# A change to a kernel

A Trainium2 kernel in raw Bass. Each change is traced through the code before it is run; then its result is given, and at the end why.

## The inputs

The reference program's inputs, by name, type and shape:

~~~text
L0_attn_x: float32 [4, 1024, 256]
L0_attn_Wq: float32 [256, 1024]
L0_attn_Wk: float32 [256, 1024]
L0_attn_Wv: float32 [256, 1024]
L0_attn_W_pre_th: float32 [16, 16]
L0_attn_W_post_th: float32 [16, 16]
L0_attn_mem_k: float32 [16, 4, 64]
L0_attn_mem_v: float32 [16, 4, 64]
L0_attn_head_scale_params: float32 [1, 16, 1, 1]
L0_attn_Wg: float32 [256, 1024]
L0_attn_bg: float32 [1024]
L0_attn_Wo: float32 [1024, 256]
L0_ffn_W_fc: float32 [1024, 256]
L0_ffn_ln_w: float32 [1024]
L0_ffn_ln_b: float32 [1024]
L0_ffn_W_proj: float32 [256, 1024]
~~~

## The kernel

This version passes the check below. Parts that the changes do not touch are left out, as marked.

~~~python
import math
import numpy as np
import concourse.bass as bass
import concourse.mybir as mybir
from contextlib import ExitStack
B, N, DIM = 4, 1024, 256
H, DH = 16, 64
MEM, TOPK = 4, 64
HID = 1024
P = 128
DC = DIM // P
FC = HID // P
HP = H // 2
# ... lines 14 to 17 left out
IB = N // P
R8 = P // H
TPB = P // R8
TPH = TPB // 2
JW = MEM + N
# ... lines 23 to 29 left out
DRING = 2
RING = 6
FAST_IB = 2
DAMP = (0.95, 0.65)
SMALL = 2.0 ** -50
# ... lines 35 to 37 left out
def width(ib):
    return MEM + P * (ib + 1)
def pieces(n):
    k = -(-n // 512)
    cuts = [n * i // k for i in range(k + 1)]
    return list(zip(cuts[:-1], cuts[1:]))
# ... lines 44 to 84 left out
def build(nc, x, Wq, Wk, Wv, pre_th, post_th, mem_kT, mem_v, hs_col, Wg, bg_col, Wo, WfcT, lnw_col, lnb_col, WpT,
# ... lines 86 to 96 left out
    with ExitStack() as top:
        def sb(name, shape):
            return top.enter_context(nc.sbuf_tensor(name, shape, F32))
        ps = [top.enter_context(nc.psum_tensor(f"bank{i}", [P, 512], F32)) for i in range(8)]
        ident = sb("ident", [P, P])
        ones = sb("ones", [P, P])
        eps = sb("eps", [P, 1])
        mkT = sb("mkT", [P, HP * MEM])
        with ExitStack() as ctx:
            ffn_w = ctx.enter_context(nc.sbuf_tensor("ffn_w1", [P, FFN_W], F32))
# ... lines 107 to 112 left out
        with ExitStack() as ctx:
            ffn_w = ctx.enter_context(nc.sbuf_tensor("ffn_w2", [P, FFN_W], F32))
# ... lines 115 to 120 left out
def weights_setup(nc, ps, ident, blocks, ones, ffn_w, wd, eps, ident_c, blocks_c, WfcT, WpT, lnw_col, lnb_col):
    Wfc, Wp, Bsum, Csum = ffn_views(ffn_w)
    with ExitStack() as ctx:
# ... lines 124 to 135 left out
        s = semaphores(nc, ctx, "w", dict(load=1, asum=1, ones=1, tot=1, link=1, wp=1, sums=1, done=1, kept=1))
# ... lines 137 to 157 left out
        def _(pe):
            pe.wait_ge(s["ones"], 1)
            pe.wait_ge(s["asum"], 2)
            nc.tensor.matmul(ps[0][:, 0:2], ones[:], asum[:], start=True, stop=True).then_inc(s["tot"], 1)
# ... lines 162 to 164 left out
            for c in range(FC):
                last = nc.tensor.matmul(ps[2][:, 0:DIM], ones[:], wb[:, c, :], start=(c == 0), stop=(c == FC - 1))
            last.then_inc(s["sums"], 1)
        @block.vector
        def _(dve):
# ... lines 170 to 176 left out
            nc.vector.memset(ones[:], 1.0).then_inc(s["ones"], 1)
# ... lines 178 to 188 left out
            for c in range(FC):
                nc.vector.tensor_scalar(wb[:, c, :], tern[:, c * DIM:(c + 1) * DIM], lnb[:, c:c + 1], None, ALU.mult)
                last = nc.vector.tensor_scalar(Wp[:, c, 0:DIM], tern[:, c * DIM:(c + 1) * DIM], lnw[:, c:c + 1], None,
                                               ALU.mult)
            last.then_inc(s["wp"], 2)
            dve.wait_ge(s["sums"], 1)
            nc.vector.tensor_copy(Bsum, ps[1][:, 0:DIM]).then_inc(s["done"], 1)
            nc.vector.tensor_copy(Csum, ps[2][:, 0:DIM]).then_inc(s["done"], 1)
def token_stage(nc, consts, tag, src, dst, qkv=None, wd=None):
    ps, ident, ones, ffn_w, eps = consts
    Wfc, Wp, Bsum, Csum = ffn_views(ffn_w)
    with ExitStack() as ctx:
# ... lines 201 to 271 left out
        def _(pe):
# ... lines 273 to 278 left out
            with pe.Fori(0, B) as b:
                for u in range(U):
                    n = u
                    def turn(k):
                        pe.wait_ge(s["xn"], (n * LNS + k + 1) * TT)
                        for c in range(DC):
                            for t in range(TT):
                                last = nc.tensor.transpose(ps[c][:, t * P:(t + 1) * P],
                                                           xn[:, t, c * P:(c + 1) * P], ident[:])
                        last.then_inc(s["tr"], 1)
                        pe.wait_ge(s["xnT"], (n * LNS + k + 1) * DC)
                    turn(0)
                    for h in range(FC):
                        if h >= 2:
                            pe.wait_ge(s["gelu"], n * FC + h - 1)
                        for c in range(DC):
                            last = nc.tensor.matmul(ps[2 + h % 2][:], Wfc[:, c, h * P:(h + 1) * P], xnT[:, c, :],
                                                    start=(c == 0), stop=(c == DC - 1))
                        last.then_inc(s["hid"], 1)
                    pe.wait_ge(s["gelu"], (n + 1) * FC)
                    pe.wait_ge(s["sq"], (n + 1) * FC)
                    for t in range(TT):
                        for h in range(FC):
                            nc.tensor.matmul(ps[4 + t][:, 0:DIM + 1], gT[:, h, t * P:(t + 1) * P], Wp[:, h, :],
                                             start=(h == 0), stop=(h == FC - 1))
                        for h in range(FC):
                            last = nc.tensor.matmul(ps[4 + t][:, DIM + 1:DIM + 2], g2T[:, h, t * P:(t + 1) * P],
                                                    ones[:, 0:1], start=(h == 0), stop=(h == FC - 1))
                        last.then_inc(s["out"], 1)
# ... lines 308 to 310 left out
                    for c in range(QC + 1):
                        if c < QC:
                            if c >= 2:
                                pe.wait_ge(s["qk"], n * QC + c - 1)
                            for k in range(DC):
                                last = nc.tensor.matmul(ps[c % 2][:],
                                                        W4[:, c // HP, k, (c % HP) * P:(c % HP + 1) * P],
                                                        xnT[:, k, :], start=(k == 0), stop=(k == DC - 1))
                            last.then_inc(s["proj"], 1)
# ... lines 320 to 325 left out
                    for c in range(HP):
                        if c >= 2:
                            pe.wait_ge(s["sig"], n * HP + c - 1)
                        for k in range(DC):
                            last = nc.tensor.matmul(ps[4 + c % 2][:], W4[:, 3, k, c * P:(c + 1) * P], xnT[:, k, :],
                                                    start=(k == 0), stop=(k == DC - 1))
                        last.then_inc(s["gate"], 1)
                    for c in range(VC):
# ... lines 334 to 336 left out
                        for k in range(DC):
                            last = nc.tensor.matmul(ps[6 + c % 2][:], xnT[:, k, t * P:(t + 1) * P],
                                                    W4[:, 2, k, h * 512:(h + 1) * 512], start=(k == 0),
                                                    stop=(k == DC - 1))
                        last.then_inc(s["val"], 1)
# ... lines 342 to 344 left out
        def _(act):
            if qkv:
                act.wait_ge(s["w_in"], 112)
                nc.scalar.activation(msq[:], mraw[:], ACT.Square).then_inc(s["memk"], 1)
                act.wait_ge(s["memk"], 2)
                nc.scalar.activation(mrt[:], ps[3][:, 0:HP * MEM], ACT.Sqrt).then_inc(s["memk"], 1)
            with act.Fori(0, B) as b:
                for u in range(U):
                    n = u
                    def norm(k):
# ... lines 355 to 358 left out
                        for c in range(DC):
                            nc.scalar.activation(xnT[:, c, :], ps[c][:], ACT.Copy).then_inc(s["xnT"], 1)
# ... lines 361 to 365 left out
                    nc.scalar.activation(f["hstd"][:], f["nv"][:], ACT.Sqrt, bias=eps[:, 0:1],
                                         scale=-1.0).then_inc(s["hstd"], 1)
# ... lines 368 to 370 left out
                    for c in range(QC + 1):
                        if c < QC:
# ... lines 373 to 375 left out
                            nc.scalar.activation(sq[:, c % 2, :], ps[c % 2][:], ACT.Square).then_inc(s["square"], 1)
# ... lines 377 to 390 left out
        def _(pool):
            with pool.Fori(0, B) as b:
                for u in range(U):
                    n = u
                    for h in range(FC):
                        pool.wait_ge(s["gelu"], n * FC + h + 1)
                        nc.gpsimd.tensor_tensor(g2T[:, h, :], gT[:, h, :], gT[:, h, :], ALU.mult).then_inc(s["sq"], 1)
                    if not qkv:
                        continue
                    for c in range(HP):
# ... lines 401 to 403 left out
                        nc.gpsimd.tensor_scalar(gs[:, c % 2, :], sg[:, c % 2, :], hs[:, c:c + 1], None,
                                                ALU.mult).then_inc(s["gs"], 1)
# ... lines 406 to 409 left out
        def _(dve):
# ... lines 411 to 417 left out
            if qkv:
# ... lines 419 to 423 left out
                nc.vector.tensor_tensor(mkT[:], mraw[:], msq[:], ALU.mult)
            with dve.Fori(0, B) as b:
                for u in range(U):
                    n = u
                    def norm(k):
# ... lines 429 to 434 left out
                        for t in range(TT):
                            nc.vector.tensor_scalar(xn[:, t, :], X[:, u, t, :], f["mv"][:, t, 0:1],
                                                    f["rstd"][:, t:t + 1], ALU.subtract, ALU.mult).then_inc(s["xn"], 1)
                    dve.wait_ge(s["x_in"][u], 16)
                    norm(0)
                    for t in range(TT):
                        dve.wait_ge(s["out"], n * TT + t + 1)
                        link(nc.vector.tensor_scalar(f["st"][:, t, :], ps[4 + t][:, DIM:DIM + 2], 1.0 / HID, None,
                                                     ALU.mult))
                    link(nc.vector.tensor_scalar(f["nmu"][:], f["st"][:, :, 0], -1.0, None, ALU.mult))
                    link(nc.vector.tensor_tensor(f["nv"][:], f["st"][:, :, 0], f["st"][:, :, 0], ALU.mult))
                    nc.vector.tensor_tensor(f["nv"][:], f["nv"][:], f["st"][:, :, 1],
                                            ALU.subtract).then_inc(s["hstat"], 1)
                    dve.wait_ge(s["hstd"], n + 1)
                    link(nc.vector.reciprocal(f["hrstd"][:], f["hstd"][:]))
                    for t in range(TT):
                        link(nc.vector.scalar_tensor_tensor(out=f["t1"][:, t], in0=Bsum, scalar=f["nmu"][:, t:t + 1],
                                                            in1=ps[4 + t][:, 0:DIM], op0=ALU.mult, op1=ALU.add))
                        link(nc.vector.scalar_tensor_tensor(out=f["t2"][:, t], in0=f["t1"][:, t],
                                                            scalar=f["hrstd"][:, t:t + 1], in1=Csum,
                                                            op0=ALU.mult, op1=ALU.add))
                        nc.vector.scalar_tensor_tensor(out=X[:, u, t], in0=f["t2"][:, t], scalar=0.5,
                                                       in1=X[:, u, t], op0=ALU.mult, op1=ALU.add).then_inc(s["res"], 1)
                    dve.wait_ge(s["res"], (n + 1) * TT)
                    if qkv:
                        norm(1)
                        for c in range(QC):
# ... lines 462 to 466 left out
                            nc.vector.scalar_tensor_tensor(out=qn[:, c % 2, :], in0=ps[c % 2][:],
                                                           scalar=QK_SCALE if c < HP else 1.0, in1=ri[:, c % 2, :],
                                                           op0=ALU.mult, op1=ALU.mult).then_inc(s["qk"], 1)
# ... lines 470 to 476 left out
                        dve.wait_ge(s["v_st"][0], 16 * (n + 1) * (VC // 2))
                        dve.wait_ge(s["v_st"][1], 16 * (n + 1) * (VC // 2))
                end_round(s, dve, b)
def attention(nc, ps, mkT, ones, qd, kd, gd, vd, x1d, x2d, sd, pre_th, post_th, mem_v, Wo_d, delta_c, mask_c,
              guess_c):
    S = IB * TPB
    MPC = [len(pieces(width(s // TPB))) for s in range(S)]
# ... lines 484 to 489 stand in the diff
    FAST = FAST_IB * TPB
    SQ = [(i - FAST + 1 if i >= FAST and k == 0 else 0) for i in range(S) for k in range(MPC[i])]
    TWO = IB // 2 - 1
    ATO = [(TWO + 1) * (hb % 2) if hb // 2 < TWO else 0 for hb in range(2 * IB)]
    with ExitStack() as ctx:
        def sb(name, shape, dt=F32):
            return ctx.enter_context(nc.sbuf_tensor(name, shape, dt))
        kT = sb("kT", [P, HP, JW])
        V = sb("V", [P, IB, INNER])
# ... lines 499 to 501 left out
        Sn = sb("Sn", [P, SNR, JW])
        Sg = sb("Sg", [P, DRING, JW])
        D = sb("D", [P, RING, JW])
        SG = sb("SG", [P, 2, JW])
        W = sb("W", [P, 2, JW])
        junk = sb("junk", [P, JW], mybir.dt.bfloat16)
        E = sb("E", [P, 2, JW])
        AT = sb("AT", [P, IB + 1, H, P // 2])
        UT = sb("UT", [P, HP, P])
        Wo = sb("Wo", [P, HP, DIM])
        x1 = sb("x1", [P, 2, DIM])
        x2 = sb("x2", [P, 2, DIM])
        delta = sb("delta", [P, P])
        wrep = sb("wrep", [P, 2, H])
        kpre = sb("kpre", [P, H, R8])
        kpost = sb("kpost", [P, H, R8])
        kr = sb("kr", [P, 2, H * R8])
        mask = sb("mask", [P, 2 * P - R8])
        top8 = sb("top8", [P, TOPK])
        guess = sb("guess", [P, 2, IB * TPB])
        iota8 = sb("iota8", [P, 8])
        half = sb("half", [P, 1])
        rmax = sb("rmax", [P, RING])
        nmax = sb("nmax", [P, RING])
        sums = sb("sums", [P, RING, 2])
        mom = sb("mom", [P, 6])
        slope = sb("slope", [P, RING])
        nt = sb("nt", [P, RING, 3])
        cnt = sb("cnt", [P, RING, 3])
        upd = sb("upd", [P, 2])
        w = sb("w", [P, RING, 5])
        m8 = sb("m8", [P, RING, 8])
        pick = sb("pick", [P, RING])
        vk = sb("vk", [P, RING])
        bad = sb("bad", [P, RING, 4])
        flag = sb("flag", [1, 2], mybir.dt.int32)
        rs = sb("rs", [P, 2])
        ri = sb("rinv", [P, 2])
        s = semaphores(nc, ctx, "t", dict(c_in=1, kpre=1, konst=1, k_in=IB, v_in=IB, q_in=2, g_in=1, mem_k=1, s_ps=1, s_sb=1,
                                    s_st=SNR, sg_in=DRING, mixed=1, d_raw=1, d_ok=1, rmax=1, nm=1, exp=1, sums=1, nt0=1, nt1=1, nt2=1,
                                    cnt1=1, cnt2=1, cnt3=1, prep=1, v=1, pick=1, vk=1, bad=1, any=1, flag=1, prob=1,
                                    link=1, general=1, chain=1,
                                    rinv=1, kr=1, post=1, at=1, av=1, ut=1, y=1, x_in=2, x_ok=1,
# ... lines 545 to 547 left out
        def _(sp):
# ... lines 549 to 551 left out
            sp.dma_start(Wo[:], Wo_d.rearrange("(c p) n -> p c n", p=P)).then_inc(s["c_in"], 16)
            sp.dma_start(vm[:], mem_v).then_inc(s["c_in"], 16)
            for i, th in enumerate((pre_th, post_th)):
                for g in range(H):
                    sp.dma_start(wrep[g * R8:(g + 1) * R8, i, :],
                                 th[g:g + 1, :].broadcast_to([R8, H])).then_inc(s["c_in"], 16)
            with sp.Fori(0, B) as b:
                def keys(ib):
                    r = slice(ib * P, (ib + 1) * P)
                    sp.dma_start(kT[:, :, MEM + ib * P:MEM + (ib + 1) * P], kd[b, :, :, r]).then_inc(s["k_in"][ib], 16)
                    if ib >= 2:
                        sp.wait_ge(s["s_ps"], HCUM[H * (ib - 1)])
                    sp.dma_start(qT[:, ib % 2], qd[b, :, :, r]).then_inc(s["q_in"][ib % 2], 16)
                def late(ib):
# ... lines 566 to 570 left out
                    if ib >= 2:
                        sp.wait_ge(s["x_ok"], ib - 1)
                    sp.dma_start(x1[:, ib % 2], x1d[b, r, :]).then_inc(s["x_in"][ib % 2], 16)
                def store(ib, h):
                    k = ib * H + h
                    n = width(ib)
                    sp.wait_ge(s["s_sb"], HCUM[k + 1])
                    sp.dma_start(sd[ib % 2, h, :, 0:n], Sn[:, k % SNR, 0:n]).then_inc(s["s_st"][k % SNR], 16)
                def load(i):
                    ib, t = i // TPB, i % TPB
                    n = width(ib)
                    if t == 0:
                        for v in range(SNR):
                            sp.wait_ge(s["s_st"][v], 16 * (H * (ib + 1) // SNR))
# ... lines 585 to 587 left out
                                 sd[ib % 2, :, t * R8:(t + 1) * R8, 0:n]).then_inc(s["sg_in"][i % DRING], 16)
                keys(0)
                for h in range(H):
                    store(0, h)
                keys(1)
                late(0)
                for i in range(DRING):
# ... lines 595 to 603 stand in the diff
                        sp.wait_ge(s["x_ok"], ib)
                        sp.dma_start(x2d[b, (ib - 1) * P:ib * P, :],
                                     x2[:, (ib - 1) % 2]).then_inc(s["x_st"][(ib - 1) % 2], 16)
                    if t == 8 and ib + 2 < IB:
                        keys(ib + 2)
                    if t == 8 and ib >= 1:
                        late(ib)
                sp.wait_ge(s["x_ok"], IB)
                sp.dma_start(x2d[b, (IB - 1) * P:IB * P, :],
                             x2[:, (IB - 1) % 2]).then_inc(s["x_st"][(IB - 1) % 2], 16)
                for v in range(2):
                    sp.wait_ge(s["x_st"][v], 16 * IB // 2)
                end_round(s, sp, b, leader=True)
        @block.tensor
        def _(pe):
            pe.wait_ge(s["c_in"], 16 * (5 + 2 * H))
            pe.wait_ge(s["kpre"], 2)
            with pe.Fori(0, B) as b:
                def scores(ib, h):
                    k = ib * H + h
                    if h == 0:
                        pe.wait_ge(s["k_in"][ib], 16)
                        if ib == 0:
                            pe.wait_ge(s["mem_k"], 1)
                        pe.wait_ge(s["q_in"][ib % 2], 16 * (ib // 2 + 1))
                    lo = DH * (h % 2)
                    for i, (c0, c1) in enumerate(pieces(width(ib))):
                        m = HCUM[k] + i
                        if m >= 2:
                            pe.wait_ge(s["s_sb"], m - 1)
                        nc.tensor.matmul(ps[m % 2][:, 0:c1 - c0], qT[lo:lo + DH, ib % 2, h // 2, :],
                                         kT[lo:lo + DH, h // 2, c0:c1], start=True, stop=True).then_inc(s["s_ps"], 1)
                def mix(i, rest):
                    if not rest:
                        pe.wait_ge(s["sg_in"][i % DRING], 16 * (i // DRING + 1))
                    for k, (c0, c1) in enumerate(pieces(width(i // TPB))):
                        if (k >= 2) != rest:
                            continue
                        m = MCUM[i] + k
                        if m >= 2:
                            pe.wait_ge(s["d_raw"], m - 1)
                        if m >= 2 and SQ[m - 2] > 0:
                            pe.wait_ge(s["sums"], SQ[m - 2])
                        nc.tensor.matmul(ps[2 + m % 2][:, 0:c1 - c0], kpre[:].rearrange("p h r -> p (h r)"),
                                         Sg[:, i % DRING, c0:c1], start=True, stop=True).then_inc(s["mixed"], 1)
                def post(i):
                    ib = i // TPB
                    pe.wait_ge(s["prob"], i + 1)
# ... lines 652 to 661 stand in the diff
                            for c in range(4 * (g - 1), min(4 * g, ib + 1)):
                                last = nc.tensor.matmul(bank[:, (c % 4) * P:(c % 4 + 1) * P],
# ... lines 664 to 676 stand in the diff
                    ib = hb // 2
                    pe.wait_ge(s["at"], PCUM[(hb + 1) * TPH])
                    if hb % 2 == 0:
# ... lines 680 to 685 stand in the diff
                        for c in range(ib + 1):
                            nc.tensor.matmul(dst, V[:, c, h * DH:(h + 1) * DH], AT[:, c + ATO[hb], h, :],
                                             start=(c == 0), stop=False)
                        last = nc.tensor.matmul(dst, vm[:, h * DH:(h + 1) * DH], AT[0:MEM, ATO[hb] + ib + 1, h, :], start=False,
                                                stop=True)
# ... lines 691 to 735 stand in the diff
                    for k, (c0, c1) in enumerate(pieces(width(i // TPB))):
                        m = MCUM[i] + k
                        act.wait_ge(s["mixed"], m + 1)
                        src, dst = ps[2 + m % 2][:, 0:c1 - c0], D[:, i % RING, c0:c1]
                        if i >= FAST and k == 0:
                            nc.scalar.activation(dst, src, ACT.Identity,
                                                 accum_out=sums[:, i % RING, 0:1]).then_inc(s["d_raw"], 1)
                            if i == FAST + 1:
                                act.wait_ge(s["sums"], 1)
                            elif i == FAST + 2:
# ... lines 746 to 752 stand in the diff
                def count(i, r):
                    n, o = width(i // TPB), i - FAST
                    act.wait_ge(s[f"nt{r}"], o + 1)
                    if r == 0:
                        act.wait_ge(s["d_ok"], i + 1)
                        act.wait_ge(s["sums"], min(o + 2, S - FAST))
                    if r == 1:
                        act.wait_ge(s["cnt1"], min(o + 2, S - FAST))
                    if r == 2 and o >= 2:
                        act.wait_ge(s["pick"], o - 1)
                    out = SG[:, i % 2, 0:n] if r == 2 else junk[:, 0:n]
                    nc.scalar.activation(out, D[:, i % RING, 0:n], ACT.Sign, bias=nt[:, i % RING, r:r + 1],
                                         accum_out=cnt[:, i % RING, r:r + 1]).then_inc(s[f"cnt{r + 1}"], 1)
                def exps(i):
                    n = width(i // TPB)
                    act.wait_ge(s["nm"], i + 1)
                    if i >= 2:
                        act.wait_ge(s["post"], PCUM[i - 1])
                    nc.scalar.activation(E[:, i % 2, 0:n], D[:, i % RING, 0:n], ACT.Exp,
                                         bias=nmax[:, i % RING:i % RING + 1]).then_inc(s["exp"], 1)
                def turned(i):
                    ib, t, hb = i // TPB, i % TPH, i // TPH
                    need = hb - 1 if ib < TWO else hb
                    if t == 0 and need >= 1:
                        act.wait_ge(s["av"], need)
# ... lines 778 to 784 stand in the diff
                        else:
                            c0, c1 = 4 * (g - 1), min(4 * g, ib + 1)
# ... lines 787 to 811 stand in the diff
            pool.wait_ge(s["c_in"], 16 * (5 + 2 * H))
            for i, k in enumerate((kpre, kpost)):
                for h in range(H):
                    last = nc.gpsimd.tensor_scalar(k[:, h, :], delta[:, 0:R8], wrep[:, i, h:h + 1], None, ALU.mult)
                last.then_inc(s["kpre"], 1)
            nc.gpsimd.memset(half[:], 0.5)
            nc.gpsimd.iota(iota8[:], [[1, 8]], base=0, channel_multiplier=0, allow_small_or_imprecise_dtypes=True).then_inc(s["konst"], 1)
            pool.wait_ge(s["kpre"], 2)
            with pool.Fori(0, B) as b:
# ... lines 821 to 823 left out
                def chain(ins):
                    links[0] += 1
                    ins.then_inc(s["chain"], 1)
                    pool.wait_ge(s["chain"], links[0])
                ts, tt = nc.gpsimd.tensor_scalar, nc.gpsimd.tensor_tensor
                def causal(i):
                    ib, t = i // TPB, i % TPB
                    n = width(ib)
                    pool.wait_ge(s["d_raw"], MCUM[i + 1])
                    d = D[:, i % RING, n - P:n]
                    tt(d, d, mask[:, P - R8 - R8 * t:2 * P - R8 - R8 * t], ALU.add).then_inc(s["d_ok"], 1)
                def first_guess(i):
                    e, n = i % RING, pieces(width(i // TPB))[0][1]
                    pool.wait_ge(s["sums"], i - FAST + 1)
# ... lines 838 to 847 stand in the diff
                       ALU.add).then_inc(s["nt0"], 1)
                def better(i, r):
                    e, n = i % RING, width(i // TPB)
                    pool.wait_ge(s[f"cnt{r}"], i - FAST + 1)
                    if i > FAST:
                        pool.wait_ge(s[f"nt{r}"], i - FAST)
                    chain(ts(upd[:, r - 1:r], cnt[:, e, r - 1:r], float(n - 2 * TOPK + 1), slope[:, e:e + 1], ALU.add,
                             ALU.mult))
                    ts(nt[:, e, r:r + 1], upd[:, r - 1:r], DAMP[r - 1], nt[:, e, r - 1:r], ALU.mult,
                       ALU.add).then_inc(s[f"nt{r}"], 1)
                def prepare(i):
                    e, n = i % RING, width(i // TPB)
                    o = i - FAST
                    pool.wait_ge(s["cnt3"], o + 1)
                    pool.wait_ge(s["prob"], i - 1)
                    chain(ts(w[:, e, 0:1], cnt[:, e, 2:3], float(n - 2 * TOPK + 1), None, ALU.add))
                    chain(ts(w[:, e, 1:2], w[:, e, 0:1], 0.0, -2.0, ALU.is_gt, ALU.mult))
                    chain(ts(w[:, e, 2:3], w[:, e, 1:2], 1.0, None, ALU.add))
                    chain(ts(w[:, e, 3:4], w[:, e, 2:3], SMALL, None, ALU.mult))
                    ts(W[:, i % 2, 0:n], D[:, i % RING, 0:n], w[:, e, 2:3], SMALL, ALU.mult, ALU.mult).then_inc(s["v"], 1)
                    chain(tt(bad[:, e, 3:4], w[:, e, 0:1], w[:, e, 2:3], ALU.mult))
                    ts(w[:, e, 4:5], bad[:, e, 3:4], -0.5, -0.5, ALU.mult, ALU.add).then_inc(s["prep"], 1)
# ... lines 870 to 907 stand in the diff
        @block.vector
        def _(dve):
            dve.wait_ge(s["konst"], 1)
            with dve.Fori(0, B) as b:
                links = [0]
                def link(ins):
# ... lines 914 to 923 stand in the diff
                    link(nc.vector.scalar_tensor_tensor(out=W[:, h, 0:n], in0=SG[:, h, 0:n], scalar=w[:, e, 2:3],
                                                        in1=W[:, h, 0:n], op0=ALU.is_equal, op1=ALU.subtract,
                                                        reverse1=True))
                    link(nc.vector.max(m8[:, e, :], W[:, h, 0:n]))
                    dve.wait_ge(s["prep"], o + 1)
# ... lines 929 to 934 stand in the diff
                    nc.vector.sem_clear(s["general"])
                    count = [0]
                    def step(ins):
                        count[0] += 1
                        ins.then_inc(s["general"], 1)
                        dve.wait_ge(s["general"], count[0])
                    for r in range(TOPK // 8):
                        t8 = top8[:, 8 * r:8 * r + 8]
                        step(nc.vector.max(t8, d if r == 0 else rest))
                        if r < TOPK // 8 - 1:
                            step(nc.vector.match_replace(out=rest, in_to_replace=t8, in_values=d if r == 0 else rest,
                                                         imm_value=NEG))
                    step(nc.vector.tensor_copy(vk[:, e:e + 1], top8[:, TOPK - 1:TOPK]))
                def threshold(i):
                    if i < FAST:
                        general(i)
                        return
                    dve.wait_ge(s["any"], i - FAST + 1)
                    nc.vector.tensor_copy(flag[0:1, i % 2:i % 2 + 1], ps[7][0:1, 511:512]).then_inc(s["flag"], 1)
                    dve.wait_ge(s["flag"], i - FAST + 1)
                    missed = dve.value_load(flag[0:1, i % 2:i % 2 + 1], min_val=0, max_val=2 * P)
                    dve.wait_ge(s["vk"], i - FAST + 1)
                    with dve.If(missed > 0):
                        general(i)
                def select(i):
                    e, n = i % 2, width(i // TPB)
                    dve.wait_ge(s["exp"], i + 1)
                    if i >= 2:
                        dve.wait_ge(s["kr"], i - 1)
                    nc.vector.scalar_tensor_tensor(out=E[:, e, 0:n], in0=D[:, i % RING, 0:n], scalar=vk[:, i % RING:i % RING + 1],
                                                   in1=E[:, e, 0:n], op0=ALU.is_ge, op1=ALU.mult,
                                                   accum_out=rs[:, e:e + 1]).then_inc(s["prob"], 1)
                    dve.wait_ge(s["prob"], i + 1)
                    nc.vector.reciprocal(ri[:, e:e + 1], rs[:, e:e + 1]).then_inc(s["rinv"], 1)
                def gated(hb):
                    ib = hb // 2
                    dve.wait_ge(s["av"], hb + 1)
                    if hb % 2 == 0:
                        dve.wait_ge(s["g_in"], 16 * (ib + 1))
                        if ib >= 1:
                            dve.wait_ge(s["y"], ib)
                    o = (hb % 2) * (P // 2)
                    nc.vector.tensor_tensor(UT[:, :, o:o + P // 2], ps[6][:].rearrange("p (c r) -> p c r", c=HP),
                                            gT[:, :, o:o + P // 2], ALU.mult).then_inc(s["ut"], 1)
                def residual(ib):
                    dve.wait_ge(s["y"], ib + 1)
# ... lines 981 to 1000 stand in the diff
    for tile in range(FAST_IB * TPB, IB * TPB):
        for r in range(R8):
            keys = MEM + tile * R8 + r + 1
            lo, hi = -8.0, 8.0
            while hi - lo > 1e-9:
                mid = (lo + hi) / 2
                if 0.5 * math.erfc(mid / math.sqrt(2)) * keys > TOPK - 0.5:
# ... lines 1008 to 1010 left out
            density = math.exp(-lo * lo / 2) / math.sqrt(2 * math.pi)
# ... lines 1012 to 1014 left out
def kernel(L0_attn_x, L0_attn_Wq, L0_attn_Wk, L0_attn_Wv, L0_attn_W_pre_th, L0_attn_W_post_th, L0_attn_mem_k,
# ... lines 1016 to 1021 left out
    head = np.asarray(L0_attn_head_scale_params).reshape(H, 1)
    p = np.arange(P)
    u = np.arange(2 * P - R8)
    layout = dict(
# ... lines 1026 to 1030 left out
        hs_col=pair_cols(np.broadcast_to(head, (H, DH)).reshape(-1)),
        Wg=np.asarray(L0_attn_Wg), bg_col=pair_cols(L0_attn_bg), Wo=np.asarray(L0_attn_Wo),
# ... lines 1033 to 1046 left out
    out = nc.dram_tensor("out_x", (B, N, DIM), F32, kind="ExternalOutput").ap()
# ... lines 1048 to 1050 left out
~~~

## The check

Each version is built for the chip and then run in the instruction-level simulator with its race detector on. The run must end, and the outputs must be finite and agree with the reference within bounds. A version can fail by a data race, a semaphore race, a deadlock, NaN or inf, wrong values, a read of memory that it has not written, or a refusal by the build. The simulator fills memory that was never written with NaN and refuses most reads of bytes that still belong to an earlier tile. The race detector takes semaphore waits and drains, with what follows from them, as order. Queue order serves between TensorE's matmuls and transposes, except in the row-tile case below; on another engine it does not order a compute instruction's write after an earlier compute instruction's read, whatever the distance. It also counts as data races, when nothing orders them, two engines on one PSUM bank and 32-partition quadrant, reads included; two matmuls from different row tiles of one tiling mode into one bank and quadrant; and two Pool instructions in which different Q7 cores both read or both write the same 16 partitions, the cores being counted from each operand's start partition. A wait on an engine's compute instruction covers its earlier compute instructions. Most reads of SBUF or PSUM bytes last written under another tensor's name are refused, padding included.

## Change 1, to the kernel above

~~~diff
--- before.py
+++ after.py
@@ -484,6 +484,8 @@
     MCUM = [sum(MPC[:s]) for s in range(S + 1)]
     HPC = [len(pieces(width(k // H))) for k in range(IB * H)]
     HCUM = [sum(HPC[:k]) for k in range(IB * H + 1)]
+    HSTEPS = 12
+    HEADS = [range(H * t // HSTEPS, H * (t + 1) // HSTEPS) if t < HSTEPS else range(0) for t in range(TPB)]
     PG = [-(-(s // TPB + 1) // 4) + 1 for s in range(S)]
     PCUM = [sum(PG[:s]) for s in range(S + 1)]
     SNR = 2
@@ -595,9 +597,9 @@
                     load(i)
                 for i in range(S):
                     ib, t = i // TPB, i % TPB
-                    if t < H // 2 and ib + 1 < IB:
-                        store(ib + 1, 2 * t)
-                        store(ib + 1, 2 * t + 1)
+                    if ib + 1 < IB:
+                        for h in HEADS[t]:
+                            store(ib + 1, h)
                     if i + DRING < S:
                         load(i + DRING)
                     if t == 10 and ib >= 1:
@@ -652,10 +654,13 @@
                     pe.wait_ge(s["kr"], i + 1)
                     for g in range(PG[i]):
                         m = PCUM[i] + g
-                        if m >= 2:
-                            pe.wait_ge(s["at"], m - 1)
-                        bank = ps[4 + m % 2]
+                        free = bank_free(i, g)
+                        if free > 0:
+                            pe.wait_ge(s["at"], free)
+                        bank = ps[7 if g == 0 else 4 + g % 2]
                         if g == 0:
+                            if i > FAST:
+                                pe.wait_ge(s["flag"], i - FAST)
                             last = nc.tensor.matmul(bank[0:MEM, 0:P], E[:, i % 2, 0:MEM], kr[:, i % 2, :],
                                                     start=True, stop=True)
                         else:
@@ -664,13 +669,18 @@
                                                         E[:, i % 2, MEM + c * P:MEM + (c + 1) * P],
                                                         kr[:, i % 2, :], start=True, stop=True)
                         last.then_inc(s["post"], 1)
+                def bank_free(i, g):
+                    for j in range(i, -1, -1):
+                        for f in reversed(range(PG[j])):
+                            if (j < i or f < g) and (f == g == 0 or (f * g > 0 and f % 2 == g % 2)):
+                                return PCUM[j] + f + 1
+                    return 0
                 def any_bad(i):
                     n = i - FAST
                     pe.wait_ge(s["bad"], n + 1)
                     if n >= 1:
                         pe.wait_ge(s["flag"], n)
-                    if i >= 19:
-                        pe.wait_ge(s["x_ok"], (i - 19) // TPB + 1)
+                    pe.wait_ge(s["at"], PCUM[i - 1] + 1)
                     nc.tensor.matmul(ps[7][0:1, 511:512], bad[:, i % RING, 0:1], ones[:, 0:1], start=True,
                                      stop=True).then_inc(s["any"], 1)
                 def values(hb):
@@ -680,6 +690,8 @@
                         pe.wait_ge(s["v_in"][ib], 16)
                     if hb >= 1:
                         pe.wait_ge(s["ut"], hb)
+                    if hb % 2 == 0 and hb >= 2:
+                        pe.wait_ge(s["x_ok"], ib)
                     for h in range(H):
                         lo = DH * (h % 2)
                         dst = ps[6][lo:lo + DH, (h // 2) * DH:(h // 2 + 1) * DH]
@@ -691,45 +703,36 @@
                     last.then_inc(s["av"], 1)
                 def project(ib):
                     pe.wait_ge(s["ut"], 2 * (ib + 1))
-                    if ib >= 1:
-                        pe.wait_ge(s["x_ok"], ib)
                     for p in range(HP):
-                        last = nc.tensor.matmul(ps[7][:, 0:DIM], UT[:, p, :], Wo[:, p, :], start=(p == 0),
+                        last = nc.tensor.matmul(ps[6][:, 0:DIM], UT[:, p, :], Wo[:, p, :], start=(p == 0),
                                                 stop=(p == HP - 1))
                     last.then_inc(s["y"], 1)
                 for h in range(H):
                     scores(0, h)
                 mix(0, False)
-                for k in range(S + 7):
+                for k in range(S + 9):
                     ib, t = k // TPB, k % TPB
+                    heads = HEADS[t] if ib + 1 < IB else range(0)
+                    if k < S:
+                        mix(k, True)
+                    for h in heads[:1]:
+                        scores(ib + 1, h)
+                    if k + 1 < S:
+                        mix(k + 1, False)
+                    for h in heads[1:]:
+                        scores(ib + 1, h)
+                    if 5 <= k < S + 5:
+                        post(k - 5)
                     if FAST + 4 <= k < S + 4:
                         any_bad(k - 4)
-                    if k < S:
-                        mix(k, True)
-                    if k + 1 < S:
-                        mix(k + 1, False)
-                    if t < H // 2 and ib + 1 < IB:
-                        scores(ib + 1, 2 * t)
-                        scores(ib + 1, 2 * t + 1)
-                    if k >= 12 and (k - 12) % TPH == 0:
-                        values((k - 12) // TPH)
-                    if 4 <= k < S + 4:
-                        post(k - 4)
-                    if k >= 22 and (k - 22) % TPB == 0:
-                        project((k - 22) // TPB)
+                    if k >= 13 and (k - 13) % TPH == 0:
+                        values((k - 13) // TPH)
+                    if k >= 24 and (k - 24) % TPB == 0:
+                        project((k - 24) // TPB)
                 end_round(s, pe, b)
         @block.scalar
         def _(act):
             with act.Fori(0, B) as b:
-                def scores(ib, h):
-                    k = ib * H + h
-                    if k >= SNR:
-                        act.wait_ge(s["s_st"][k % SNR], 16 * (k // SNR))
-                    for i, (c0, c1) in enumerate(pieces(width(ib))):
-                        m = HCUM[k] + i
-                        act.wait_ge(s["s_ps"], m + 1)
-                        nc.scalar.activation(Sn[:, k % SNR, c0:c1], ps[m % 2][:, 0:c1 - c0],
-                                             ACT.Copy).then_inc(s["s_sb"], 1)
                 def mixed(i):
                     if i >= RING:
                         act.wait_ge(s["prob"], i - RING + 1)
@@ -746,7 +749,7 @@
                                 act.wait_ge(s["cnt1"], 1)
                             elif i >= FAST + 3:
                                 act.wait_ge(s["cnt2"], i - 3 - FAST + 1)
-                            nc.scalar.activation(junk[:, 0:c1 - c0], src, ACT.Square,
+                            nc.scalar.activation(junk[:, 0:c1 - c0], src, ACT.Square, scale=1.0 / math.sqrt(c1 - c0),
                                                  accum_out=sums[:, i % RING, 1:2]).then_inc(s["sums"], 1)
                         else:
                             nc.scalar.activation(dst, src, ACT.Copy).then_inc(s["d_raw"], 1)
@@ -778,7 +781,7 @@
                     for g in range(PG[i]):
                         m = PCUM[i] + g
                         act.wait_ge(s["post"], m + 1)
-                        bank = ps[4 + m % 2]
+                        bank = ps[7 if g == 0 else 4 + g % 2]
                         if g == 0:
                             dst = AT[0:MEM, ATO[hb] + ib + 1, :, t * R8:(t + 1) * R8]
                             src = bank[0:MEM, 0:P].rearrange("p (h r) -> p h r", h=H)
@@ -787,25 +790,19 @@
                             dst = AT[:, c0 + ATO[hb]:c1 + ATO[hb], :, t * R8:(t + 1) * R8]
                             src = bank[:, 0:(c1 - c0) * P].rearrange("p (c h r) -> p c h r", h=H, r=R8)
                         nc.scalar.activation(dst, src, ACT.Copy).then_inc(s["at"], 1)
-                for h in range(H):
-                    scores(0, h)
-                for k in range(S + 4):
-                    ib, t = k // TPB, k % TPB
+                for k in range(S + 6):
                     if FAST + 3 <= k < S + 3:
                         count(k - 3, 2)
                     if k < S:
                         mixed(k)
-                    if t < H // 2 and ib + 1 < IB:
-                        scores(ib + 1, 2 * t)
-                        scores(ib + 1, 2 * t + 1)
+                    if k >= 6:
+                        turned(k - 6)
                     if FAST + 1 <= k < S + 1:
                         count(k - 1, 0)
                     if FAST + 2 <= k < S + 2:
                         count(k - 2, 1)
-                    if 3 <= k < S + 3:
-                        exps(k - 3)
-                    if k >= 4:
-                        turned(k - 4)
+                    if 4 <= k < S + 4:
+                        exps(k - 4)
                 end_round(s, act, b)
         @block.gpsimd
         def _(pool):
@@ -838,10 +835,9 @@
                     if i > FAST:
                         pool.wait_ge(s["nt0"], i - FAST)
                     chain(ts(mom[:, 0:1], sums[:, e, 0:1], -1.0 / n, None, ALU.mult))
-                    chain(ts(mom[:, 1:2], sums[:, e, 1:2], 1.0 / n, None, ALU.mult))
-                    chain(tt(mom[:, 2:3], mom[:, 0:1], mom[:, 0:1], ALU.mult))
-                    chain(tt(mom[:, 3:4], mom[:, 1:2], mom[:, 2:3], ALU.subtract))
-                    chain(ts(mom[:, 5:6], mom[:, 3:4], 0.0, None, ALU.max))
+                    chain(ts(mom[:, 3:4], mom[:, 0:1], mom[:, 0:1], sums[:, e, 1:2], ALU.mult,
+                             ALU.subtract))
+                    chain(ts(mom[:, 5:6], mom[:, 3:4], -1.0, 0.0, ALU.mult, ALU.max))
                     chain(tt(mom[:, 4:5], mom[:, 5:6], half[:], ALU.pow))
                     chain(ts(slope[:, e:e + 1], mom[:, 4:5], guess[:, 1, i:i + 1], None, ALU.mult))
                     ts(nt[:, e, 0:1], mom[:, 4:5], guess[:, 0, i:i + 1], mom[:, 0:1], ALU.mult,
@@ -870,38 +866,29 @@
                 def judge(i):
                     e, o = i % RING, i - FAST
                     pool.wait_ge(s["pick"], o + 1)
-                    chain(tt(bad[:, e, 2:3], nt[:, e, 2:3], w[:, e, 3:4], ALU.mult))
-                    chain(tt(bad[:, e, 1:2], m8[:, e, 0:1], bad[:, e, 2:3], ALU.add))
-                    chain(ts(bad[:, e, 2:3], bad[:, e, 1:2], 0.0, None, ALU.is_equal))
-                    chain(ts(bad[:, e, 1:2], bad[:, e, 3:4], -15.5, None, ALU.is_lt))
-                    tt(bad[:, e, 0:1], bad[:, e, 1:2], bad[:, e, 2:3], ALU.add).then_inc(s["bad"], 1)
-                    ts(vk[:, e:e + 1], pick[:, e:e + 1], w[:, e, 2:3], 1.0 / SMALL, ALU.mult,
-                       ALU.mult).then_inc(s["vk"], 1)
-                def negate_max(i):
-                    pool.wait_ge(s["rmax"], i + 1)
-                    e = i % RING
-                    ts(nmax[:, e:e + 1], rmax[:, e:e + 1], -1.0, None, ALU.mult).then_inc(s["nm"], 1)
+                    chain(ts(bad[:, e, 2:3], nt[:, e, 2:3], w[:, e, 3:4], m8[:, e, 0:1], ALU.mult, ALU.add))
+                    chain(ts(bad[:, e, 1:2], bad[:, e, 2:3], 0.0, None, ALU.is_equal))
+                    ts(bad[:, e, 0:1], bad[:, e, 3:4], -15.5, bad[:, e, 1:2], ALU.is_lt,
+                       ALU.add).then_inc(s["bad"], 1)
                 def spread(i):
                     pool.wait_ge(s["rinv"], i + 1)
                     if i >= 2:
                         pool.wait_ge(s["post"], PCUM[i - 1])
                     ts(kr[:, i % 2, :], kpost[:].rearrange("p h r -> p (h r)"), ri[:, i % 2:i % 2 + 1], 1.0,
                        ALU.mult, ALU.mult).then_inc(s["kr"], 1)
-                for k in range(S + 4):
+                for k in range(S + 5):
+                    if k < S:
+                        causal(k)
                     if FAST + 3 <= k < S + 3:
                         prepare(k - 3)
-                    if k < S:
-                        causal(k)
-                    if 4 <= k:
-                        spread(k - 4)
+                    if k >= 5:
+                        spread(k - 5)
                     if FAST <= k < S:
                         first_guess(k)
                     if FAST + 1 <= k < S + 1:
                         better(k - 1, 1)
                     if FAST + 2 <= k < S + 2:
                         better(k - 2, 2)
-                    if 2 <= k < S + 2:
-                        negate_max(k - 2)
                     if FAST + 3 <= k < S + 3:
                         judge(k - 3)
                 end_round(s, pool, b)
@@ -914,10 +901,21 @@
                     links[0] += 1
                     ins.then_inc(s["link"], 1)
                     dve.wait_ge(s["link"], links[0])
+                def scores(ib, h):
+                    k = ib * H + h
+                    if k >= SNR:
+                        dve.wait_ge(s["s_st"][k % SNR], 16 * (k // SNR))
+                    for i, (c0, c1) in enumerate(pieces(width(ib))):
+                        m = HCUM[k] + i
+                        dve.wait_ge(s["s_ps"], m + 1)
+                        nc.vector.tensor_copy(Sn[:, k % SNR, c0:c1], ps[m % 2][:, 0:c1 - c0]).then_inc(s["s_sb"], 1)
                 def row_max(i):
                     dve.wait_ge(s["d_ok"], i + 1)
                     nc.vector.tensor_reduce(rmax[:, i % RING:i % RING + 1], D[:, i % RING, 0:width(i // TPB)],
                                             mybir.AxisListType.X, ALU.max).then_inc(s["rmax"], 1)
+                    dve.wait_ge(s["rmax"], i + 1)
+                    nc.vector.tensor_scalar(nmax[:, i % RING:i % RING + 1], rmax[:, i % RING:i % RING + 1], -1.0,
+                                            None, ALU.mult).then_inc(s["nm"], 1)
                 def search(i):
                     e, h, n, o = i % RING, i % 2, width(i // TPB), i - FAST
                     dve.wait_ge(s["v"], o + 1)
@@ -929,6 +927,9 @@
                     nc.vector.scalar_tensor_tensor(out=top8[:, 0:8], in0=iota8[:], scalar=w[:, e, 4:5],
                                                    in1=m8[:, e, :], op0=ALU.is_equal, op1=ALU.mult,
                                                    accum_out=pick[:, e:e + 1]).then_inc(s["pick"], 1)
+                    dve.wait_ge(s["pick"], o + 1)
+                    nc.vector.tensor_scalar(vk[:, e:e + 1], pick[:, e:e + 1], w[:, e, 2:3], 1.0 / SMALL, ALU.mult,
+                                            ALU.mult).then_inc(s["vk"], 1)
                 def general(i):
                     e, n = i % RING, width(i // TPB)
                     d, rest = D[:, e, 0:n], W[:, i % 2, 0:n]
@@ -981,20 +982,28 @@
                     dve.wait_ge(s["x_in"][ib % 2], 16 * (ib // 2 + 1))
                     if ib >= 2:
                         dve.wait_ge(s["x_st"][ib % 2], 16 * (ib // 2))
-                    nc.vector.tensor_tensor(x2[:, ib % 2, :], ps[7][:, 0:DIM], x1[:, ib % 2, :],
+                    nc.vector.tensor_tensor(x2[:, ib % 2, :], ps[6][:, 0:DIM], x1[:, ib % 2, :],
                                             ALU.add).then_inc(s["x_ok"], 1)
-                for k in range(S + 8):
-                    if k >= 23 and (k - 23) % TPB == 0:
-                        residual((k - 23) // TPB)
-                    if 4 <= k < S + 4:
-                        threshold(k - 4)
-                        select(k - 4)
+                for h in range(H):
+                    scores(0, h)
+                for k in range(S + 9):
+                    ib, t = k // TPB, k % TPB
+                    heads = HEADS[t] if ib + 1 < IB else range(0)
+                    if 5 <= k < S + 5:
+                        threshold(k - 5)
+                        select(k - 5)
+                    for h in heads[:1]:
+                        scores(ib + 1, h)
                     if 1 <= k < S + 1:
                         row_max(k - 1)
+                    for h in heads[1:]:
+                        scores(ib + 1, h)
                     if FAST + 3 <= k < S + 3:
                         search(k - 3)
-                    if k >= 13 and (k - 13) % TPH == 0:
-                        gated((k - 13) // TPH)
+                    if k >= 14 and (k - 14) % TPH == 0:
+                        gated((k - 14) // TPH)
+                    if k >= 24 and (k - 24) % TPB == 0:
+                        residual((k - 24) // TPB)
                 end_round(s, dve, b)
 def guess_table():
     table = np.zeros((P, 2, IB * TPB), np.float32)
~~~

### Trace

**Step 1. Hunks in order.**
- `HSTEPS`, `HEADS`: 16 heads spread over 12 of the 16 turns. SP stores follow it, and so do `scores` on PE and DVE.
- `post`: group 0 moves to `ps[7]`, others to `ps[4 + g % 2]`. The `at` wait now comes from `bank_free`, and a `flag` wait is added.
- `any_bad`: the `x_ok` wait becomes `pe.wait_ge(s["at"], PCUM[i - 1] + 1)`.
- `values`: new `x_ok` wait. `project`: moves from `ps[7]` to `ps[6]` and loses its `x_ok` wait.
- PE loop: S + 9 turns. New order is mix rest, `scores` of `heads[:1]`, mix, `scores` of `heads[1:]`, `post(k-5)`, `any_bad(k-4)`, `values` at 13, `project` at 24.
- ACT: loses `scores`; Square gets a scale; `turned` reads the new banks at `k-6`, before the counts; `exps` at `k-4`.
- Pool: moments and `judge` are fused; `negate_max` and `vk` leave; `spread` at `k-5`; `causal` goes first.
- DVE: gains `scores`, `nmax`, `vk`; `residual` reads `ps[6]`; offsets shift.

Constants: S=128, TPB=16, TPH=8, FAST=32, RING=6, TWO = 8//2-1 = 3. MPC is 1 for blocks 0 to 2, 2 for 3 to 6, and 3 for block 7 (1028 columns).

**Step 2. HEADS.** H*t//12 for t=0..12 gives 0,1,2,4,5,6,8,9,10,12,13,14,16. Every head appears once, in ascending order, on SP, PE and DVE alike. Index `k = ib*H + h` stays monotone, so `s_ps`, `s_sb` and `s_st` counts keep their meaning. Each turn has one or two heads, and block ib+1 is stored by turn 11, before `load` of its first tile at turn 14 (i + 2). Closed.

**Step 3. DVE `scores`.** PE's matmul m waits `s_sb >= m-1`, so the DVE copy of m-2 from the same bank has ended. The DVE copy waits `s_ps >= m+1`. The write to `Sn[:, k % 2]` waits `s_st[k % SNR] >= 16*(k//2)`, all earlier stores of that slot. Banks 0 and 1 have no other reader in the printed attention code after ACT's `scores` is removed. Closed by those three waits.

**Step 4. Bank 7, PE, ACT and DVE together.** Could ACT's read of group 0 meet DVE's flag copy in quadrant 0? `any_bad(i)` waits for ACT's copy of group 0 of tile i-1, and the flag copy of i waits `any`. ACT's group 0 read of i follows `post(i)`, which waits `prob >= i+1`; `select(i)` runs on DVE after `dve.wait_ge(s["flag"], i - FAST + 1)`. So the flag read of i lies between the two ACT reads. The PE write of group 0 of i is ordered after it the same way. No bank conflict.

**Step 5. `bank_free`.** For g=0 the previous use is group 0 of i-1, giving PCUM[i-1]+1. For g=1 it is group 1 of i-1 (bank 5). For g=2 in blocks 4 to 7 it is group 2 of i-1 (bank 4). At i=64 no earlier g=2 exists and 0 is returned; bank 4 is then unused. Reuse is covered. In time, `post(k-5)` waits for `turned(k-6)`, in ACT turn k. Of PE's work, ACT's `mixed(k)` before it waits only for mixes already issued. That wait can be met.

**Step 6. Is the new wait in `any_bad` reachable in PE's order?** At PE turn k, `any_bad(k-4)` waits `at >= PCUM[k-5]+1`: the first copy of `turned(k-5)`, in ACT turn k+1. That copy needs `post(k-5)` group 0, issued just before on PE. What else does ACT wait for there? `turned` begins with:

`need = hb - 1 if ib < TWO else hb`
`if t == 0 and need >= 1: act.wait_ge(s["av"], need)`

with t = i % 8 and hb = i // 8. The `av` increments come from `values`, one each: `last.then_inc(s["av"], 1)`.

**Step 7. Trips of that chain with numbers.**
- i=40 (hb=5, ib=2 < 3): need=4, which is `values(3)`, issued at PE turn 13+24 = 37. It is needed at PE turn 45 by `any_bad(41)`. Fine.
- i=48 (hb=6, ib=3, not below TWO): need=6, so `values(5)` must be complete. `values(5)` is issued when k-13 = 40, at PE turn 53.
- PE turn 53 runs in program order: mix rest of 53, one score head, `mix(54, False)`, `post(48)`, `any_bad(49)`, and only then `values(5)`.
- `any_bad(49)` is active since 36 <= 53 < 132. It waits `at >= PCUM[48]+1`, the group 0 copy of `turned(48)`.
- `turned(48)` on ACT waits `av >= 6`. At that time PE has completed `values(0)` to `values(4)`, so `av` is 5.

PE stands in `any_bad(49)`, ahead of `values(5)` on its own instruction stream; ACT stands in `turned(48)`. Neither can advance. The TensorE queue does not help: matmuls stay in program order, and a PE wait holds what follows. The old order put `values` ahead of `post`, and the old `any_bad` had no `at` wait.

**Step 8. Can anything else raise `av` or `at`?** `av` has one printed increment, in `values`; `at` has one, in `turned`. The first round starts with both at zero. Copies of tile 47 bring `at` to PCUM[48] exactly, one short. The cycle is independent of the data and of the schedule. How `end_round` resets counts is left out, but round 0 does not reach it.

**Step 9. A second suspicion on the same wait.** In block 7, `mixed(112)` needs its third piece, issued by `mix(112, True)` at PE turn 112. `any_bad(107)` at PE turn 111 waits for `turned(106)` in ACT turn 112, which comes after `mixed(112)`. That is another cycle, met later.

**Step 10. Remaining places, briefly.**
- `ps[6]`: `project(ib)` waits `ut >= 2(ib+1)`, so both gated reads are done; the next `values` of an even hb waits `x_ok >= ib`, after `residual` reads. Ordered.
- Moments: mom0 = -mean; mom0² - E[x²] is minus the variance, then times -1 and clamped at 0. With scale 1/sqrt(n) the accumulated squares already give E[x²]. The algebra holds.
- `judge`: nt*w3 + m8, compared with 0, then the `is_lt` result plus that flag; same values as before, all SBUF on Pool.
- `nmax`: DVE writes slot i % 6 after `rmax`; `d_ok` for i follows ACT's `mixed(i)`, issued after `exps(i-6)`. Ordered.
- `vk`: waits for its own `pick`; `w` column 2 is covered by the earlier `prep` wait. Ordered.

**Step 11. Weighing.** No race or refused operand was found in the printed lines before the stall. The cycle of PE `any_bad(49)` and ACT `turned(48)` occurs on every schedule in the first round, at PE turn 53, with the block 7 cycle behind it. The run is expected to stop there without finishing: a deadlock.

Verdict before the run: it deadlocks (chance of passing: 3 in 100).

### Result

The version deadlocked.

~~~text
DeadlockException: Deadlock detected!
simulate(): machine quiescent with 17 timeline(s) still parked — deadlock:
  Core 0: PE waits for ACT, ACT waits for PE.
  The program has branches, so an instruction said to be still to come may never run.
  Core 0: PE is stuck at I-3771 (Matmult, kernel.py:684): t_at0 (Sem209) is 96 and must be >= 97. ACT I-7134 (Activation, kernel.py:792) adds 1 on each pass of its loop, and 
~~~

## Trying a fix

Steps 6 to 9 found it: `t_at0` 96 is PE's, `PCUM[48]`, and 97 is the wait of `any_bad(49)`; ACT's part is cut. The repair keeps that bank 7 wait, issuing `any_bad(k - 5)` a turn later, after `mix(k, True)` and before the scores whose copies follow `threshold`.

~~~diff
--- before.py
+++ after.py
@@ -716,4 +716,6 @@
                     if k < S:
                         mix(k, True)
+                    if FAST + 5 <= k < S + 5:
+                        any_bad(k - 5)
                     for h in heads[:1]:
                         scores(ib + 1, h)
@@ -724,6 +726,4 @@
                     if 5 <= k < S + 5:
                         post(k - 5)
-                    if FAST + 4 <= k < S + 4:
-                        any_bad(k - 4)
                     if k >= 13 and (k - 13) % TPH == 0:
                         values((k - 13) // TPH)
~~~

`any_bad(k - 5)` now needs `turned(k - 6)` of ACT turn k. `values(5)` at turn 53 precedes `any_bad(49)` at 54, and `mix(k, True)` precedes the wait in block 7. DVE's `threshold(k - 5)` depends on the same PE turn, but no score copy of that turn is needed first. Bank 7 still alternates in guarded order. The risk left is tighter coupling through left-out waits, or a race hidden behind the stall. Chance of passing: 84 in 100.

The patched version passed the check.

The run confirms that both cycles are gone: the simulated check passed, though the patched version was not run on a chip. The patch cures the fault; the `at` wait on bank 7 stays and is met in time. It gives up the turn of lead that `any_bad` had over `post` of the same tile, so `threshold(k - 5)` now depends on PE work of turn k. Neither hunk was run alone.

## Why change 1 failed

The deciding rule is that a wait holds everything after it on its engine's stream, so a wait whose release depends on a later instruction of that same stream cannot be met.

Before the change, group 0 did not use bank 7, `any_bad` had no `at` wait, and `values` stood ahead of `post` in the PE turn.

A chip would hang too: the Trainium skill's "Debugging Trainium Hangs" lists unsatisfiable semaphore waits as a cause.

The trace in hindsight. The forecast of a deadlock before the run was right, by the real cause; steps 7 and 8 decided it.

Step 2 says "Each turn has one or two heads"; that holds for turns 0 to 11, and turns 12 to 15 have `range(0)`. Step 7 lists "one score head" at turn 53; `HEADS[5]` is range(6, 8), so a second head follows `mix(54, False)`. Step 1 puts ACT's `turned` "before the counts"; `count(k - 3, 2)` still stands ahead of it in the turn. None of these touches the cycle.

Step 9's second cycle holds in the code, but the failing run stopped before it. Moving `values` ahead of `any_bad` would have left it in place. In the patched version `any_bad(107)` is issued at PE turn 112, after `mix(112, True)`, so that cycle is gone as well.

The left-out `end_round` in step 8 does not matter in round 0.

To carry over. When a change adds a cross-engine wait or reorders calls inside a skewed loop, follow the awaited increment through the other engine's own waits, at block boundaries especially, and check that every instruction of the waiting engine on which the release depends stands ahead of the wait in that engine's stream.
